# A change to a kernel

A Trainium2 kernel in raw Bass. Each change is traced through the code before it is run; then its result is given, and at the end why.

## The inputs

From the reference program:

~~~python
kernel_name = 'mk_early_fusion_d1_tok_img768_r4_188ae3'
~~~

The reference program's inputs, by name, type and shape:

~~~text
x: float32 [8, 3, 112, 112]
txt: float32 [8, 128, 192]
L0_tok_W: float32 [768, 192]
L0_tok_b: float32 [192]
L0_tok_positions: float32 [1, 192, 14, 14]
L0_tok_cls_embedding: float32 [1, 1, 192]
L0_attn_e: float32 [2, 512, 192]
L0_attn_p: float32 [2, 512, 192]
L0_attn_ln_w: float32 [192]
L0_attn_W_qk: float32 [12, 192]
L0_attn_W_o: float32 [192, 2304]
L0_attn_wte: float32 [50257, 192]
L0_ffn_gate_w: float32 [192, 16]
L0_ffn_gate_b: float32 [16]
L0_ffn_bias: float32 [16]
L0_ffn_Wu: float32 [16, 192, 128]
L0_ffn_bu: float32 [16, 128]
L0_ffn_Wg: float32 [16, 192, 128]
L0_ffn_bg: float32 [16, 128]
L0_ffn_Wd: float32 [16, 128, 192]
L0_ffn_bd: float32 [16, 192]
L0_ffn_sWu: float32 [192, 128]
L0_ffn_sbu: float32 [128]
L0_ffn_sWg: float32 [192, 128]
L0_ffn_sbg: float32 [128]
L0_ffn_sWd: float32 [128, 192]
L0_ffn_sbd: float32 [192]
~~~

## The kernel

This version passes the check below. Parts that the changes do not touch are left out, as marked.

~~~python
import math
from contextlib import ExitStack
import numpy as np
import concourse.bass as bass
from concourse import mybir
F32 = mybir.dt.float32
F32R = mybir.dt.float32r
BF16 = mybir.dt.bfloat16
ALU = mybir.AluOpType
ACT = mybir.ActivationFunctionType
AX = mybir.AxisListType
P = 128
# ... lines 13 to 17 left out
        self.sem, self.base, self.n = sem, 0, 0
# ... lines 19 to 21 left out
    def mark(self, ins):
        ins.then_inc(self.sem, 1)
        self.n += 1
def early_fusion_kernel(nc, x, txt, tok_W, tok_b, tok_pos, tok_cls, ln_w, W_qk, W_o, wte,
                        gate_w, gate_b, bias, experts, bdown, rows, out):
    PAIRS, _, KX, _ = x.shape
    B = 2 * PAIRS
    NTXT, _, E = txt.shape
    NPOS = 49
    NIMG = 1 + NPOS
    S = NIMG + NTXT
    TAIL = S - P
    NH = W_qk.shape[1] // 2
    EB = E - P
    V = wte.shape[0]
    NW, _, WX = experts.shape
    NE = NW - 1
    HID = P
    GRP = 4
    UPB = NH // GRP
    UPP = 2 * UPB
# ... lines 43 to 46 left out
    NCH = NH * E // P
    SCALE = float(E) ** -0.5
    WROWS = V // P
    WR = 14
# ... lines 51 to 54 left out
    NT = 3 * PAIRS
    GT = 4
    NG = NT // GT
    ROWS_OF = [COLS[t % 3][1] for t in range(NT)]
    GROUP = [[(sum(ROWS_OF[GT * g:GT * g + j]), ROWS_OF[GT * g + j]) for j in range(GT)] for g in range(NG)]
    WIDE = [sum(n for _, n in tiles) for tiles in GROUP]
    GW = max(WIDE)
    TG = NE // 2
    TOPK = 4
# ... lines 64 to 69 stand in the diff
        def sb(name, shape, dt=F32):
            return ctx.enter_context(nc.sbuf_tensor(name, shape, dt))
        def sem(name):
            return ctx.enter_context(nc.semaphore(name))
        bank = [ctx.enter_context(nc.psum_tensor(f"bank{n}", [P, 512], F32)) for n in range(8)]
        ident = sb("ident", [P, P])
# ... lines 76 to 82 left out
        shift = sb("shift", [P, 2])
        nreg = sb("nreg", [P, 2])
# ... lines 85 to 99 stand in the diff
                n *= d
# ... lines 101 to 107 stand in the diff
        SIDE = [bank[n][:, 0:2 * P] for n in range(2)]
        SIDE_TAIL = [bank[n][:, 2 * P:2 * P + S] for n in range(2)]
        lnw = sb("lnw", [P, E])
        gwa = sb("gwa", [P, NE])
        gwb = sb("gwb", [P, NE])
# ... lines 113 to 118 stand in the diff
        z = sb("z", [P, 2, 2, E])
        st = sb("st", [P, 4, 6])
# ... lines 121 to 127 left out
        qa = part_of(area_a, 0, P, 2, 3, NH, 64)
        qb = part_of(area_b, 0, P, 2, 3, NH, 64)
# ... lines 130 to 138 stand in the diff
        wbar = sb("wbar", [P, 3, E])
        wrest = sb("wrest", [P, E])
        avg = sb("avg", [P, 2])
        cbc = sb("cbc", [P, E])
        xf = hin[:].rearrange("p b c e -> p (b c e)").rearrange("p (t e) -> p t e", t=NT)
        lg = sb("lg", [P, GT, NE])
        mx = sb("mx", [P, GT])
        sc = sb("sc", [P, GT, NE])
        sel = sb("sel", [P, GT, NE])
        gs = sb("gs", [P, GT, TG])
        top8 = sb("top8", [P, GT, 8])
        above = sb("above", [P, GT, NE])
        tied = sb("tied", [P, GT, NE])
# ... lines 152 to 162 stand in the diff
            return bank[7][:, 0:E] if t == 0 and i < PAIRS - 1 else bank[4][:, t * E:(t + 1) * E]
        def expert_at(e, plain):
            kept, a, o = (area_k, area_a, area_o) if plain else (round_k, round_a, round_o)
            if e < LATE:
                region, at = (kept, e * WX) if e < KEPT else (a, (e - KEPT) * WX)
            else:
                region, at = o, 2 * HID * (NW - WAH0) + (e - LATE) * WX
            return region[:, at:at + WX]
# ... lines 171 to 176 left out
        def wa(e):
            return wx(e)[:, 0:2 * HID].rearrange("p (c k) -> p c k", c=2)
        def wb(e):
            return wx(e)[:, 2 * HID:4 * HID].rearrange("p (c k) -> p c k", c=2)
        def wal(e):
# ... lines 182 to 193 stand in the diff
        wbc = [area_w[:, (8 + r) * GW:(9 + r) * GW] for r in range(RING - 1)] + [area_b[:, 8 * GW:9 * GW]]
        s_const = sem("s_const")
        s_x = [sem(f"s_x{i}") for i in range(PAIRS)]
# ... lines 197 to 200 left out
        s_small2 = sem("s_small2")
# ... lines 202 to 215 left out
        scores_of = [sem("scores_first_two"), sem("scores_last_two")]
# ... lines 217 to 228 left out
        proj_read = sem("proj_read")
# ... lines 230 to 240 left out
        gate_psum = sem("gate_psum")
        nmx_ready = sem("nmx_ready")
# ... lines 243 to 249 stand in the diff
        wbc_in = [sem(f"wbc_in{r}") for r in range(RING)]
# ... lines 251 to 254 left out
        up_ready = sem("up_ready")
# ... lines 256 to 262 stand in the diff
        dve_own = sem("dve_own")
        pool_own = sem("pool_own")
        block = ctx.enter_context(nc.Block())
        @block.sync
        def _(sp):
            TM = P - NIMG
            def text_in(n, b0, b1):
                sp.dma_start(hin[NIMG:P, b0:b1, 0, :], txt[0:TM, b0:b1, :]).then_inc(s_text[n], 16)
                sp.dma_start(hin[0:TAIL, b0:b1, 1, :], txt[TM:NTXT, b0:b1, :]).then_inc(s_text[n], 16)
            sp.dma_start(ximg[:, 0], x[0]).then_inc(s_x[0], 16)
            sp.wait_ge(s_zero, 1)
            text_in(0, 0, 2)
            sp.dma_start(hin[NIMG - 1:NIMG, :, 0, :], tok_cls[0].rearrange("a (c e) -> a c e", c=1)
                         .broadcast_to([1, B, E])).then_inc(s_text[0], 16)
            sp.dma_start(ximg[:, 1], x[1]).then_inc(s_x[1], 16)
            text_in(1, 2, B)
            for i in range(2, PAIRS):
                sp.dma_start(ximg[:, i], x[i]).then_inc(s_x[i], 16)
            for k in range(2):
                sp.dma_start(htail[TAIL * k:TAIL * k + TAIL, :, :], txt[TM:NTXT, k::2, :]).then_inc(s_text[1], 16)
            sp.dma_start(woT[:], W_o).then_inc(s_wo, 16)
            sp.dma_start(gwa[:], gate_w[0:P, :]).then_inc(s_small2, 16)
            sp.dma_start(gwb[:], gate_w[P:2 * P, :]).then_inc(s_small2, 16)
            sp.dma_start(gbb[:], gate_b.rearrange("(a e) -> a e", a=1).broadcast_to([P, NE])).then_inc(s_small2, 16)
            sp.dma_start(rbias[:], bias.rearrange("(a e) -> a e", a=1).broadcast_to([P, NE])).then_inc(s_small2, 16)
            sp.dma_start(bdx[:], bdown).then_inc(s_small2, 16)
            for side in range(2):
                sp.wait_ge(wte_in[side], 8 * NCHUNK)
            for e in range(KEPT):
                sp.dma_start(wx(e), experts[e]).then_inc(w_in[e], 16)
            sp.wait_ge(scores_of[1], UPP * PAIRS)
# ... lines 294 to 301 stand in the diff
                    if m >= RING:
                        sp.wait_ge(weighted, m - RING + 1)
                    sp.dma_start(wbc[m % RING][:, 0:WIDE[g]],
                                 rows[g, e:e + 1, 0:WIDE[g]].broadcast_to([P, WIDE[g]])).then_inc(wbc_in[m % RING], 16)
                    if m == RING - 1:
# ... lines 307 to 314 stand in the diff
        def _(pool):
            own = Tally(pool_own)
            wte_v = wte[0:P * WROWS, :].rearrange("(p c r) e -> c p r e", p=P, r=WR)
            own.mark(pool.memset(ident[:], 0.0))
# ... lines 319 to 361 left out
            pool.memset(wts[:], 1.0).then_inc(s_const, 1)
# ... lines 363 to 376 left out
            pool.wait_ge(scores_of[1], 1)
# ... lines 378 to 389 left out
            def x_low_a(g):
                w = WIDE[g]
                pool.wait_ge(xfT_act, 4 * g + 2)
                pool.tensor_tensor(xal[:, g % 2, 0:w], fa[:, 0:w], xah[:, g % 2, 0:w].bitcast(F32), ALU.subtract).then_inc(x_low, 1)
            def x_low_b(g):
                w = WIDE[g]
                pool.wait_ge(xfT_act, 4 * g + 4)
                pool.tensor_tensor(xbl[:, g % 2, 0:w], fb[:, 0:w], xbh[:, g % 2, 0:w].bitcast(F32), ALU.subtract).then_inc(x_low, 1)
# ... lines 398 to 419 stand in the diff
                        if k == 5:
                            x_low_b(g + 1)
                        if k == 15 and g + 2 < NG:
                            rstd(GT, PAIRS + g + 3)
        @block.scalar
        def _(act):
            act.dma_start(wtok[:], tok_W).then_inc(s_tokw, 16)
            act.dma_start(postab[:], tok_pos).then_inc(s_pos, 16)
            act.dma_start(tokb[:], tok_b.rearrange("(a e) -> a e", a=1).broadcast_to([P, E])).then_inc(s_pos, 16)
            act.dma_start(w2[:], W_qk.rearrange("p (c h) -> p c h", c=2)).then_inc(s_small, 16)
            act.dma_start(lnw[:], ln_w.rearrange("(a e) -> a e", a=1).broadcast_to([P, E])).then_inc(s_small, 16)
            def turn_out(b, bt):
                act.wait_ge(xnT_psum, bt + 1)
                act.activation(xa[:, b, :], bank[7][:, 0:SP], ACT.Copy).then_inc(xnT_ready, 1)
                act.activation(xb[0:64, b, :], bank[7][0:64, SP:2 * SP], ACT.Copy)
                act.activation(xb[64:P, b, :], bank[7][0:64, SP:2 * SP], ACT.Copy).then_inc(xnT_ready, 1)
            def exps(u, U):
                sl = u % 2
                for k in range(2):
# ... lines 439 to 443 left out
                    act.activation(pt[:, sl, k, :], SIDE_TAIL[k], ACT.Exp, bias=nmax[:, sl, 4 + k:5 + k],
                                   accum_out=psums[:, sl, 4 + k:5 + k]).then_inc(exp_of[k], 1)
            def prob_out(u, U):
                act.wait_ge(turned_main, U + 1)
                at = 0 if u < UPB else TAIL
                act.activation(pT0[:, :, at:at + P], bank[2][:, :].rearrange("p (j t) -> p j t", j=GRP),
                               ACT.Copy).then_inc(probT_main, 1)
            def mix_out(u, U):
                g, b = u % UPB, u // UPB
                act.wait_ge(pv_done, 3 * U + 2)
                act.activation(oT[:, 6 * g:6 * g + 2, b * S:(b + 1) * S],
                               bank[4][:, 0:2 * S].rearrange("p (j t) -> p j t", j=2), ACT.Copy).then_inc(ot_act, 1)
# ... lines 456 to 470 left out
            def features_a(g):
                w = WIDE[g]
                act.wait_ge(xfT_psum, 2 * g + 1)
                act.activation(fa[:, 0:w], bank[7][:, 0:w], ACT.Copy).then_inc(xfT_act, 1)
                act.activation(xah[:, g % 2, 0:w], bank[7][:, 0:w], ACT.Copy).then_inc(xfT_act, 1)
            def features_b(g):
                w = WIDE[g]
                act.wait_ge(xfT_psum, 2 * g + 2)
                act.activation(fb[:, 0:w], bank[7][:, 0:w], ACT.Copy).then_inc(xfT_act, 1)
                act.activation(xbh[:, g % 2, 0:w], bank[7][:, 0:w], ACT.Copy).then_inc(xfT_act, 1)
            def exps_of_gates(g):
                act.wait_ge(nmx_ready, g + 1)
                act.activation(sc[:], lg[:], ACT.Exp).then_inc(gexp, 1)
# ... lines 484 to 491 stand in the diff
                if e >= 2:
                    act.wait_ge(wbs_ready, e - 1)
                act.activation(wbt[:, e % 2], wb(e), ACT.Copy, scale=sign[:, 0:1]).then_inc(wh_ready, 1)
            def silu(n, e):
                sl = n % 2
                act.wait_ge(up_ready, n + 1)
                if n >= 2:
                    act.wait_ge(hid_ready, n - 1)
                w = WIDE[n // STEPS]
                act.activation(sil[:, sl, 0:w], bank[sl][:, 0:w], ACT.Silu, bias=bcol(e, 0)).then_inc(silu_ready, 1)
            def pair(i, last):
                U = UPP * i
                for u in range(UPP - 1):
# ... lines 505 to 512 left out
                        turn_out(0, 2 * i + 2)
                    if u == 3 and last:
# ... lines 515 to 520 stand in the diff
                mix_out(4, U + 4)
                prob_out(5, U + 5)
# ... lines 523 to 531 left out
            for i in range(PAIRS - 1):
                pair(i, False)
            pair(PAIRS - 1, True)
# ... lines 535 to 541 stand in the diff
                for k in range(STEPS):
# ... lines 543 to 548 stand in the diff
                        if k == 5:
                            features_b(g + 1)
                        if k == 7:
# ... lines 552 to 559 stand in the diff
                pe.wait_ge(s_x[i], 16)
                for k in range(KX):
                    last = pe.matmul(emb_bank[i][:, 0:E], ximg[:, i, k, :], wtok[:, k, :], start=(k == 0), stop=(k == KX - 1))
# ... lines 563 to 572 left out
            def turn_in(b, bt, i):
                pe.wait_ge(z_ready, 2 * i + b + 1)
                if i == 1:
                    pe.wait_ge(s_hin, PAIRS)
# ... lines 577 to 581 left out
                pe.transpose(bank[7][0:64, SP + P:2 * SP], z[0:64, b, 1, P:E], ident[0:64, 0:64]).then_inc(xnT_psum, 1)
            def scores(u, U):
# ... lines 584 to 595 left out
                for k in range(2):
                    pe.matmul(mains[k], identb[:], cmask[:].rearrange("p (a t) -> p a t", a=1).broadcast_to([P, 2, P]),
                              start=False, stop=False, skip_group_check=True)
                    pe.matmul(SIDE_TAIL[k][:, P:S], identb[:], tmask[:, 0:TAIL], start=False, stop=False,
                              skip_group_check=True)
# ... lines 601 to 604 left out
                for k in range(2):
                    at, side = slice(h + 2 * k, h + 2 * k + 2), ROWS[k]
                    pe.matmul(SIDE_TAIL[k], qb[side, b, 2, at, :].rearrange("p j t -> p (j t)"), xb[side, b, 0:S],
                              start=False, stop=True, skip_group_check=True).then_inc(scores_of[k], 1)
# ... lines 609 to 611 left out
            def turn_probs(u, U):
                sl = u % 2
# ... lines 614 to 622 left out
            def mix(u, U, i):
# ... lines 624 to 627 left out
                if u == 0:
                    if not isinstance(i, int) or i:
                        pe.wait_ge(proj_read, 3 * i)
# ... lines 631 to 643 left out
                for q in range(2):
                    if U:
                        pe.wait_ge(*((ot_act, U) if q == 0 else (ot_dve, 2 * U)))
                    o = bank[4 + q][:, 0:2 * S].rearrange("p (j t) -> p j t", j=2)
                    pe.matmul(o, xn[:, b, 0, 0:P], pT0[:, 2 * q:2 * q + 2, :], start=True, stop=True)
                    pe.matmul(o[:, :, tl], xn[:, b, 1, 0:P], pT1[:, 2 * q:2 * q + 2, :], start=False,
                              stop=True, skip_group_check=True).then_inc(pv_done, 1)
# ... lines 651 to 657 stand in the diff
            def turn_b(g):
                pe.wait_ge(xfT_act, 4 * g + 2)
                for j, (at, n) in enumerate(GROUP[g]):
                    last = pe.transpose(bank[7][:, at:at + n], xf[0:n, GT * g + j, P:2 * P], ident[0:n, 0:n])
                last.then_inc(xfT_psum, 1)
            def gate(g):
                pe.wait_ge(xfT_act, 4 * g + 4)
                for j, (at, n) in enumerate(GROUP[g]):
                    o = bank[7][0:n, j * NE:(j + 1) * NE]
                    pe.matmul(o, fa[:, at:at + n], gwa[:], start=True, stop=False)
                    last = pe.matmul(o, fb[:, at:at + n], gwb[:], start=False, stop=True)
                last.then_inc(gate_psum, 1)
# ... lines 670 to 676 stand in the diff
                if t == 0 and first == 0:
                    pe.wait_ge(ot_act, UPP * i + UPB)
                    pe.wait_ge(ot_dve, 2 * (UPP * i + UPB))
                    if i == PAIRS - 1:
                        pe.wait_ge(ot_act, UPP * PAIRS)
                    else:
                        pe.wait_ge(xnT_ready, 4 * i + 8)
                if t == 1 and first == 0:
                    pe.wait_ge(ot_act, UPP * (i + 1))
                    pe.wait_ge(ot_dve, 2 * UPP * (i + 1))
# ... lines 687 to 713 left out
            def pair(i, last):
# ... lines 715 to 741 left out
                if last:
                    pe.wait_ge(s_small2, 80)
# ... lines 744 to 759 left out
            def products(dst, c, g, e):
# ... lines 761 to 764 left out
                pe.matmul(o, high, xal[:, p, 0:w], start=False, stop=False)
# ... lines 766 to 772 stand in the diff
                    pe.wait_ge(wal_ready, e + 1)
                    pe.wait_ge(wbs_ready, e + 1)
                if e == 0:
                    pe.wait_ge(xfT_act, 4 * g + 4)
                    pe.wait_ge(x_low, 2 * g + 2)
# ... lines 778 to 804 stand in the diff
                        if k == 4:
                            turn_b(g + 1)
                        if k == 5:
# ... lines 808 to 816 stand in the diff
            def link(ins):
                own.mark(ins)
                dve.wait_ge(dve_own, own.at)
# ... lines 820 to 831 left out
            def embeds_out(i):
                dve.wait_ge(s_embps, i + 1)
                for half in range(2):
                    rows = slice(64 * half, 64 * half + NPOS)
                    last = dve.tensor_tensor(hin[0:NPOS, 2 * i + half, 0, :], emb_bank[i][rows, 0:E], postab[rows, :], ALU.add)
                last.then_inc(s_hin, 1)
            def stats_begin(tiles, add, done=()):
# ... lines 839 to 847 left out
                dve.tensor_scalar(ve[:, 0:n], mv[:, 0:n, 1], add, None, ALU.add).then_inc(var_ready, 1)
            def norm_begin(h, done=()):
                stats_begin([h[:, 0, 0, :], h[:, 0, 1, :], h[:, 1, 0, :], h[:, 1, 1, :]], EPS * EPS / (1.0 + EPS), done)
            def norm_end(i, h, batches=range(2)):
                dve.wait_ge(rstd_ready, i + 1)
                for b in batches:
# ... lines 854 to 857 left out
                    dve.tensor_tensor(z[:, b], z[:, b], lnw[:].rearrange("p (a e) -> p a e", a=1)
                                      .broadcast_to([P, 2, E]), ALU.mult).then_inc(z_ready, 1)
# ... lines 860 to 862 left out
            def queries(b, bt, groups=range(UPB)):
                dve.wait_ge(xnT_ready, 2 * bt + 2)
                for g in groups:
# ... lines 866 to 868 left out
                    dve.tensor_tensor(qa[:, b, :, heads, :], keys, scales, ALU.mult).then_inc(qa_ready, 1)
            def maxima(u, U):
                sl = u % 2
                for k in range(2):
                    dve.wait_ge(scores_of[k], U + 1)
# ... lines 874 to 877 left out
            def divide(u, U):
                sl = u % 2
# ... lines 880 to 903 left out
            def residual(i, tiles):
                for t in tiles:
# ... lines 906 to 909 left out
                    dve.scalar_tensor_tensor(out=R[0:n, 3 * i + t, :], in0=src, scalar=nreg[0:n, m:m + 1], in1=old,
                                             op0=ALU.mult, op1=ALU.add).then_inc(proj_read, 1)
# ... lines 912 to 927 left out
            def correct(g):
                dve.wait_ge(proj_read, GT * (g + 1))
# ... lines 930 to 936 left out
            def experts_in(g, part=range(GT)):
                dve.wait_ge(rstd_ready, PAIRS + g + 1)
# ... lines 939 to 946 left out
            def w_stack(e):
                dve.wait_ge(wh_ready, 2 * e + 2)
                dve.scalar_tensor_tensor(out=wbs(e), in0=wb(e), scalar=upper[:, 0:1],
                                         in1=wbt[:, e % 2].bitcast(F32), op0=ALU.mult, op1=ALU.add).then_inc(wbs_ready, 1)
            def weigh(n):
# ... lines 952 to 955 left out
                dve.tensor_tensor(sil[:, n % 2, 0:w], sil[:, n % 2, 0:w], wbc[m % RING][:, 0:w], ALU.mult).then_inc(weighted, 1)
            def fuse(n):
                sl, e = n % 2, n % STEPS
                dve.wait_ge(gt_ready, n + 1)
                if e:
                    dve.wait_ge(weighted, n - n // STEPS)
                else:
                    dve.wait_ge(silu_ready, n + 1)
                if n >= 2:
                    dve.wait_ge(down_done, n - 1)
# ... lines 966 to 976 stand in the diff
            embeds_out(0)
# ... lines 978 to 980 left out
            dve.scalar_tensor_tensor(out=w2[:], in0=w2[:], scalar=SCALE, in1=w2[:], op0=ALU.mult,
                                     op1=ALU.mult).then_inc(s_w2, 1)
# ... lines 983 to 992 left out
            def rows(v, n):
                return v.rearrange("p (t a) -> p t a", a=1).broadcast_to([P, GT, n])
            def softmax_start(i):
                link(dve.tensor_reduce(mx[:], lg[:], AX.X, ALU.max))
                dve.tensor_tensor(lg[:], lg[:], rows(mx[:], NE), ALU.subtract).then_inc(nmx_ready, 1)
            def softmax_end(i):
                dve.wait_ge(gexp, i + 1)
                link(dve.tensor_reduce(mx[:], sc[:], AX.X, ALU.add))
                link(dve.reciprocal(mx[:], mx[:]))
# ... lines 1002 to 1007 stand in the diff
                for t in range(GT):
                    own.mark(dve.max(out=top8[:, t, :], in_=v[:, t, 0:n]))
                dve.wait_ge(dve_own, own.at)
                fourth = top8[:, :, TOPK - 1:TOPK].broadcast_to([P, GT, n])
# ... lines 1012 to 1028 left out
            def keep_groups():
                pairs = above[:, :, 0:TG].rearrange("p t (g a) -> p t g a", a=1).broadcast_to([P, GT, TG, 2])
                link(dve.tensor_tensor(sel[:].rearrange("p t (g a) -> p t g a", a=2),
                                       sel[:].rearrange("p t (g a) -> p t g a", a=2), pairs, ALU.mult))
                link(dve.tensor_scalar(gs[:], above[:, :, 0:TG], -1.0, -NEVER, ALU.add, ALU.mult))
                pairs = gs[:].rearrange("p t (g a) -> p t g a", a=1).broadcast_to([P, GT, TG, 2])
# ... lines 1035 to 1042 stand in the diff
                    divide(u, U + u)
                    maxima(u + 1, U + u + 1)
# ... lines 1045 to 1072 left out
                    if last:
# ... lines 1074 to 1076 left out
                        if u in (1, 2):
                            half = slice(WR // 2 * (u - 1), WR // 2 * u)
                            own.mark(dve.tensor_tensor(wacc[:, 0, half, :], wacc[:, 0, half, :], wacc[:, 1, half, :], ALU.add))
                        if u == 3:
                            part = wacc[:, 0]
                            dve.wait_ge(dve_own, own.at)
                            link(dve.tensor_tensor(part[:, 0:7, :], part[:, 0:7, :], part[:, 7:14, :], ALU.add))
                            dve.tensor_tensor(part[:, 0:3, :], part[:, 0:3, :], part[:, 4:7, :],
                                              ALU.add).then_inc(wsum_ready, 1)
# ... lines 1086 to 1108 left out
                else:
# ... lines 1110 to 1121 left out
                    first_four(sel, NE)
                    first_of_ties(NE)
                    weights_out(0)
                residual(i, range(3) if last else range(2))
# ... lines 1126 to 1131 stand in the diff
                    if k:
                        weigh(n)
                    fuse(n)
# ... lines 1135 to 1141 stand in the diff
                        if k == 6:
                            logits(g + 1)
# ... lines 1144 to 1153 left out
                        if k == 12:
                            first_of_ties(NE)
                            weights_out(g + 1)
                        if k == 14 and g + 2 < NG:
# ... lines 1158 to 1163 stand in the diff
_OUTS = [((128, 12, 192), 'float32')]
def _patches(x):
# ... lines 1166 to 1189 left out
def _experts(Wu, bu, Wg, bg, Wd, sWu, sbu, sWg, sbg, sWd):
    up, gt, dn = [np.concatenate([s[None], w]) for s, w in ((sWu, Wu), (sWg, Wg), (sWd, Wd))]
# ... lines 1192 to 1194 left out
def _tokens(r):
    out = np.zeros((8, 178, 192), r.dtype)
    for b in range(8):
        i, k = b // 2, b % 2
        rows = r[:, 3 * i + k]
# ... lines 1200 to 1202 left out
def kernel(**inputs):
# ... lines 1204 to 1209 left out
    given = {name: _np.asarray(a) for name, a in inputs.items()}
# ... lines 1211 to 1217 stand in the diff
        arrays[f"in_{name}_dram"] = a
        args.append(nc.dram_tensor(f"in_{name}_dram", a.shape, _mybir.dt.from_np(a.dtype), kind="ExternalInput").ap())
    args.append(nc.dram_tensor("gate_rows", [3, 16, 484], _mybir.dt.float32).ap())
    for i, (shape, dtype) in enumerate(_OUTS):
# ... lines 1222 to 1226 left out
~~~

## The check

Each version is built for the chip and then run in the instruction-level simulator with its race detector on. The run must end, and the outputs must be finite and agree with the reference within bounds. A version can fail by a data race, a semaphore race, a deadlock, NaN or inf, wrong values, a read of memory that it has not written, or a refusal by the build. The simulator fills memory that was never written with NaN and refuses most reads of bytes that still belong to an earlier tile.

## Change 1, to the kernel above

~~~diff
--- before.py
+++ after.py
@@ -64,6 +64,8 @@
     ROUTE = 2.5
     KEPT = 8
     WAH0 = 3
+    EARLY = 4
+    WSUM = 81
     RING = 4
     STEPS = NW
     with ExitStack() as ctx:
@@ -85,15 +87,14 @@
         nnreg = sb("nnreg", [P, 2])
         upper = sb("upper", [P, 1])
         sign = sb("sign", [P, 1])
-        wtok = sb("wtok", [P, KX, E])
         postab = sb("postab", [P, E])
         tokb = sb("tokb", [P, E])
         sizes = (("area_a", 2 * NH * SP), ("area_b", 2 * NH * SP), ("area_o", NCH * CW), ("area_w", 2 * WR * E),
-                 ("area_k", KEPT * WX))
+                 ("area_k", KEPT * WX), ("area_t", NCH * E), ("area_e", KX * E), ("area_p", 2 * GRP * P + 4 * S + GRP * S))
         with ExitStack() as plain:
-            area_a, area_b, area_o, area_w, area_k = [plain.enter_context(nc.sbuf_tensor(n, [P, c], F32)) for n, c in sizes]
-        round_a, round_b, round_o, round_w, round_k = [ctx.enter_context(nc.sbuf_tensor(n + "_r", [P, c], F32R))
-                                                       for n, c in sizes]
+            area_a, area_b, area_o, area_w, area_k, area_t, area_e, area_p = [plain.enter_context(nc.sbuf_tensor(n, [P, c], F32)) for n, c in sizes]
+        round_a, round_b, round_o, round_w, round_k, round_t, round_e, round_p = [
+            ctx.enter_context(nc.sbuf_tensor(n + "_r", [P, c], F32R)) for n, c in sizes]
         def part_of(area, at, *shape):
             n = 1
             for d in shape[1:]:
@@ -101,7 +102,8 @@
             names = "abcd"[:len(shape) - 1]
             dims = {c: d for c, d in zip(names, shape[1:])}
             return area[0:shape[0], at:at + n].rearrange(f"p ({' '.join(names)}) -> p {' '.join(names)}", **dims)
-        woT = sb("woT", [P, NCH, E])
+        woT = part_of(area_t, 0, P, NCH, E)
+        wtok = part_of(area_e, 0, P, KX, E)
         w2 = sb("w2", [P, 2, NH])
         w2a, w2b = w2[:, 0], w2[:, 1]
         ROWS = [slice(0, 64), slice(64, P)]
@@ -113,6 +115,7 @@
         gbb = sb("gbb", [P, NE])
         rbias = sb("rbias", [P, NE])
         bdx = sb("bdx", [P, E])
+        bdr = sb("bdr", [P, E], F32R)
         hin = sb("hin", [P, B, 2, E])
         htail = sb("htail", [P, PAIRS, E])
         R = sb("R", [P, NT, E])
@@ -130,9 +133,9 @@
         nmax = sb("nmax", [P, 2, 6])
         psums = sb("psums", [P, 2, 6])
         rsum = sb("rsum", [P, 6])
-        pm = sb("pm", [P, 2, GRP, P])
-        pt = sb("pt", [P, 2, 2, S])
-        pT0 = sb("pT0", [P, GRP, S])
+        pm = part_of(area_p, 0, P, 2, GRP, P)
+        pt = part_of(area_p, 2 * GRP * P, P, 2, 2, S)
+        pT0 = part_of(area_p, 2 * GRP * P + 4 * S, P, GRP, S)
         pT1 = sb("pT1", [P, GRP, TAIL])
         oT = part_of(area_o, 0, P, NCH, CW)
         ximg = area_o[:, 0:PAIRS * KX * P].rearrange("p (i k t) -> p i k t", i=PAIRS, k=KX)
@@ -152,11 +155,13 @@
         room = sb("room", [P, GT])
         PAD = 8
         scan = sb("scan", [P, 2, GT, PAD + NE])
-        wts = sb("wts", [P, NT, NW])
+        wts = sb("wts", [P, GT, 3 * 32])
         emb_bank = [bank[n] for n in (6, 5, 4, 7)]
         LATE = KEPT + area_a.shape[1] // WX
-        def summed(j, n):
-            return bank[4 + j // 2][0:n, j % 2 * E:(j % 2 + 1) * E]
+        def summed_back(j):
+            return bank[6 + j // 2][:, j % 2 * 2 * P:(j % 2 + 1) * 2 * P]
+        def back(half):
+            return bank[6 + half][:, :].rearrange("p (j e) -> p j e", j=2)
         def projected(i, t):
             if t == 2:
                 return bank[5][0:TT, 0:E]
@@ -182,12 +187,22 @@
             return expert_at(e, False)[:, 0:2 * HID].rearrange("p (c k) -> p c k", c=2)
         def wbs(e):
             return expert_at(e, False)[:, 2 * HID:4 * HID].rearrange("p (c k) -> p c k", c=2)
-        def wdn(e):
+        def wd(e):
             return wx(e)[:, 4 * HID:4 * HID + E]
+        def wda_low(e):
+            return expert_at(e, False)[:, 4 * HID:4 * HID + P]
+        def wdh(e):
+            region, at = (round_e, 2 * P * e) if e < EARLY else (round_t, 2 * P * (e - EARLY))
+            return region[:, at:at + 2 * P]
         def bcol(e, c):
             return wx(e)[:, 4 * HID + E + c:4 * HID + E + c + 1]
         wbt = sb("wbt", [P, 2, 2, HID], F32R)
-        sil, hidT, wT = [part_of(area_b, 2 * n * GW, P, 2, GW) for n in range(3)]
+        sil, hidT = [part_of(area_b, 2 * n * GW, P, 2, GW) for n in range(2)]
+        hid_low = part_of(round_b, 2 * GW, P, 2, GW)
+        hid_high = part_of(round_p, 2 * GRP * P, P, 2, GW)
+        wT = area_b[:, 4 * GW:5 * GW]
+        wTr = round_b[:, 5 * GW:6 * GW]
+        summed_a, summed_b = [area_p[:, n * GW:(n + 1) * GW] for n in range(2)]
         fa, fb = [area_b[:, n * GW:(n + 1) * GW] for n in (6, 7)]
         wacc = part_of(area_w, 0, P, 2, WR, E)
         xah, xal, xbh, xbl = [part_of(round_w, 2 * n * GW, P, 2, GW) for n in range(4)]
@@ -243,7 +258,6 @@
         gexp = sem("gexp")
         wts_ready = sem("wts_ready")
         wT_psum = sem("wT_psum")
-        wT_zero = sem("wT_zero")
         wT_ready = sem("wT_ready")
         w_in = [sem(f"w_in{e}") for e in range(NW)]
         wrow_out = sem("wrow_out")
@@ -256,7 +270,18 @@
         gt_ready = sem("gt_ready")
         silu_ready = sem("silu_ready")
         hid_ready = sem("hid_ready")
+        hid_high_ready = sem("hid_high_ready")
+        hid_low_ready = sem("hid_low_ready")
+        wdh_ready = sem("wdh_ready")
+        wdl_ready = sem("wdl_ready")
+        bd_high = sem("bd_high")
+        bd_ready = sem("bd_ready")
+        wT_low = sem("wT_low")
+        biases_in = sem("biases_in")
         down_done = sem("down_done")
+        summed_act = sem("summed_act")
+        summed_dve = sem("summed_dve")
+        turned_back = sem("turned_back")
         out_read = sem("out_read")
         out_done = sem("out_done")
         last_out = sem("last_out")
@@ -294,8 +319,8 @@
             for e in range(KEPT, LATE):
                 sp.dma_start(wx(e), experts[e]).then_inc(w_in[e], 16)
             for g in range(NG):
-                sp.wait_ge(wT_ready, g + 1)
-                sp.dma_start(rows[g, :, 0:WIDE[g]], wT[0:NE, g % 2, 0:WIDE[g]]).then_inc(wrow_out, 16)
+                sp.wait_ge(wT_ready, 2 * g + 1)
+                sp.dma_start(rows[g, :, 0:WIDE[g]], wT[0:NE, 0:WIDE[g]]).then_inc(wrow_out, 16)
                 sp.wait_ge(wrow_out, 16 * (g + 1))
                 for e in range(NE):
                     m = NE * g + e
@@ -307,8 +332,8 @@
                         sp.wait_ge(wo_done, 3 * PAIRS)
                         for late in range(LATE, NW):
                             sp.dma_start(wx(late), experts[late]).then_inc(w_in[late], 16)
-            sp.wait_ge(out_read, NT - 1)
-            sp.dma_start(out[:, NT - GT:NT - 1, :], R[:, NT - GT:NT - 1, :]).then_inc(last_out, 16)
+            sp.wait_ge(out_read, 2 * NG - 1)
+            sp.dma_start(out[:, NT - GT:NT - 2, :], R[:, NT - GT:NT - 2, :]).then_inc(last_out, 16)
             sp.wait_ge(out_done, 16 * (NG - 1))
             sp.wait_ge(last_out, 32)
         @block.gpsimd
@@ -398,22 +423,36 @@
             def w_low(e):
                 pool.wait_ge(wh_ready, 2 * e + 1)
                 pool.tensor_tensor(wal(e), wa(e), wah(e).bitcast(F32), ALU.subtract).then_inc(wal_ready, 1)
+            def down_low(e):
+                pool.wait_ge(wdh_ready, e + 1)
+                pool.tensor_tensor(wdh(e)[:, E:2 * P], wd(e)[:, P:E], wdh(e)[:, P:E].bitcast(F32), ALU.subtract).then_inc(wdl_ready, 1)
+                pool.tensor_tensor(wda_low(e), wd(e)[:, 0:P], wdh(e)[:, 0:P].bitcast(F32), ALU.subtract).then_inc(wdl_ready, 1)
+            def hidden_low(n):
+                sl, w = n % 2, WIDE[n // STEPS]
+                pool.wait_ge(hid_high_ready, n + 1)
+                pool.tensor_tensor(hid_low[:, sl, 0:w], hidT[:, sl, 0:w], hid_high[:, sl, 0:w].bitcast(F32),
+                                   ALU.subtract).then_inc(hid_low_ready, 1)
+            w_low(0)
+            w_low(1)
+            down_low(0)
+            down_low(1)
             rstd(GT, PAIRS + 1)
-            w_low(0)
             x_low_a(0)
-            w_low(1)
             x_low_b(0)
+            w_low(2)
             rstd(GT, PAIRS + 2)
-            w_low(2)
-            pool.wait_ge(scores_of[1], UPP * PAIRS)
-            pool.memset(wT[:], 0.0).then_inc(wT_zero, 1)
+            down_low(2)
+            down_low(3)
             for g in range(NG):
-                if g:
-                    pool.wait_ge(out_read, GT * g)
-                    pool.dma_start(out[:, GT * (g - 1):GT * g, :], R[:, GT * (g - 1):GT * g, :]).then_inc(out_done, 16)
                 for k in range(STEPS):
+                    hidden_low(STEPS * g + k)
+                    if g and k == 2:
+                        pool.wait_ge(out_read, 2 * g)
+                        pool.dma_start(out[:, GT * (g - 1):GT * g, :], R[:, GT * (g - 1):GT * g, :]).then_inc(out_done, 16)
                     if g == 0 and k + WAH0 < NW:
                         w_low(k + WAH0)
+                    if g == 0 and k + EARLY < NW:
+                        down_low(k + EARLY)
                     if g + 1 < NG:
                         if k == 4:
                             x_low_a(g + 1)
@@ -484,8 +523,21 @@
             def rows_out(g):
                 w = WIDE[g]
                 act.wait_ge(wT_psum, g + 1)
-                act.wait_ge(wT_zero, 1)
-                act.activation(wT[0:NW, g % 2, 0:w], bank[7][0:NW, 0:w], ACT.Copy).then_inc(wT_ready, 1)
+                if g:
+                    act.wait_ge(wrow_out, 16 * g)
+                    act.wait_ge(biases_in, g)
+                act.activation(wT[0:WSUM, 0:w], bank[7][0:WSUM, 0:w], ACT.Copy).then_inc(wT_ready, 1)
+                act.activation(wTr[0:WSUM, 0:w], bank[7][0:WSUM, 0:w], ACT.Copy).then_inc(wT_ready, 1)
+            def down_high(e):
+                act.wait_ge(w_in[e], 16)
+                act.activation(wdh(e)[:, 0:E], wd(e), ACT.Copy).then_inc(wdh_ready, 1)
+            def hidden_high(n):
+                sl, w = n % 2, WIDE[n // STEPS]
+                act.wait_ge(hid_ready, n + 1)
+                act.activation(hid_high[:, sl, 0:w], hidT[:, sl, 0:w], ACT.Copy).then_inc(hid_high_ready, 1)
+            def summed_out(g):
+                act.wait_ge(down_done, STEPS * (g + 1))
+                act.activation(summed_a[:, 0:WIDE[g]], bank[4][:, 0:WIDE[g]], ACT.Copy).then_inc(summed_act, 1)
             def w_high(e):
                 act.wait_ge(w_in[e], 16)
                 act.activation(wah(e), wa(e), ACT.Copy).then_inc(wh_ready, 1)
@@ -515,6 +567,8 @@
                         w_high(0)
                     if u == 4 and last:
                         w_high(1)
+                        down_high(0)
+                        down_high(1)
                     if u == 4 and not last:
                         act.wait_ge(xnT_ready, 4 * i + 6)
                         queries_b(0, 2 * i + 2, [0])
@@ -535,7 +589,11 @@
             features_a(0)
             features_b(0)
             w_high(2)
+            down_high(2)
             exps_of_gates(0)
+            down_high(3)
+            act.wait_ge(s_small2, 80)
+            act.activation(bdr[:], bdx[:], ACT.Copy).then_inc(bd_high, 1)
             rows_out(0)
             act.wait_ge(wo_done, 3 * PAIRS)
             for g in range(NG):
@@ -543,6 +601,8 @@
                     silu(STEPS * g + k, k)
                     if g == 0 and k + WAH0 < NW:
                         w_high(k + WAH0)
+                    if g == 0 and k + EARLY < NW:
+                        down_high(k + EARLY)
                     if g + 1 < NG:
                         if k == 4:
                             features_a(g + 1)
@@ -552,8 +612,12 @@
                             exps_of_gates(g + 1)
                         if k == 14:
                             rows_out(g + 1)
-            act.wait_ge(out_read, NT)
-            act.dma_start(out[:, NT - 1, :], R[:, NT - 1, :]).then_inc(last_out, 16)
+                    hidden_high(STEPS * g + k)
+                    if g and k == 0:
+                        summed_out(g - 1)
+            summed_out(NG - 1)
+            act.wait_ge(out_read, 2 * NG)
+            act.dma_start(out[:, NT - 2:NT, :], R[:, NT - 2:NT, :]).then_inc(last_out, 16)
         @block.tensor
         def _(pe):
             def embed(i):
@@ -651,7 +715,8 @@
             def turn_a(g):
                 pe.wait_ge(xf_ready, g + 1)
                 if g:
-                    pe.wait_ge(wT_ready, g)
+                    pe.wait_ge(wT_ready, 2 * g)
+                    pe.wait_ge(out_read, 2 * (g - 1))
                 for j, (at, n) in enumerate(GROUP[g]):
                     last = pe.transpose(bank[7][:, at:at + n], xf[0:n, GT * g + j, 0:P], ident[0:n, 0:n])
                 last.then_inc(xfT_psum, 1)
@@ -670,7 +735,7 @@
             def turn_rows(g):
                 pe.wait_ge(wts_ready, g + 1)
                 for j, (at, n) in enumerate(GROUP[g]):
-                    last = pe.transpose(bank[7][0:NW, at:at + n], wts[0:n, GT * g + j, :], ident[0:n, 0:n])
+                    last = pe.transpose(bank[7][0:3 * 32, at:at + n], wts[0:n, j, :], ident[0:n, 0:n])
                 last.then_inc(wT_psum, 1)
             def project(i, t, first=0, end=NCH):
                 at, n = COLS[t]
@@ -766,7 +831,7 @@
                 pe.matmul(o, low, xah[:, p, 0:w], start=False, stop=False)
                 pe.matmul(o, both, xbh[:, p, 0:w], start=False, stop=False)
                 return pe.matmul(o, both, xbl[:, p, 0:w], start=False, stop=True)
-            def up_gate(n):
+            def up(n):
                 sl, g, e = n % 2, n // STEPS, n % STEPS
                 if g == 0:
                     pe.wait_ge(wh_ready, 2 * e + 2)
@@ -778,27 +843,64 @@
                 if n >= 2:
                     pe.wait_ge(silu_ready, n - 1)
                 products(bank[sl], 0, g, e).then_inc(up_ready, 1)
+            def gate_of(n):
+                sl, g, e = n % 2, n // STEPS, n % STEPS
                 if n >= 2:
                     pe.wait_ge(hid_ready, n - 1)
                 products(bank[2 + sl], 1, g, e).then_inc(gt_ready, 1)
+            def down_high(n):
+                sl, g, e = n % 2, n // STEPS, n % STEPS
+                w = WIDE[g]
+                h, first = hid_high[:, sl, 0:w], e == 0
+                pe.wait_ge(hid_high_ready, n + 1)
+                if g == 0:
+                    pe.wait_ge(wdl_ready, 2 * e + 2)
+                if first and g == 0:
+                    pe.wait_ge(proj_read, 3 * PAIRS)
+                elif first:
+                    pe.wait_ge(summed_act, g)
+                    pe.wait_ge(summed_dve, g)
+                pe.matmul(bank[4][:, 0:w], wdh(e)[:, 0:P], h, start=first, stop=False, skip_group_check=True)
+                pe.matmul(bank[5][:, 0:w], wdh(e)[:, P:2 * P], h, start=first, stop=False, skip_group_check=True)
+                pe.matmul(bank[4][:, 0:w], wda_low(e), h, start=False, stop=False, skip_group_check=True)
+            def down_low(n):
+                sl, g, e = n % 2, n // STEPS, n % STEPS
+                w = WIDE[g]
+                h, last = hid_low[:, sl, 0:w], e == STEPS - 1
+                pe.wait_ge(hid_low_ready, n + 1)
+                pe.matmul(bank[4][:, 0:w], wdh(e)[:, 0:P], h, start=False, stop=last, skip_group_check=True)
+                pe.matmul(bank[5][:, 0:w], wdh(e)[:, P:2 * P], h, start=False, stop=last,
+                          skip_group_check=True).then_inc(down_done, 1)
             def down_biases(g):
-                pe.wait_ge(wT_ready, g + 1)
-                pe.wait_ge(*((out_read, GT * g) if g else (proj_read, 3 * PAIRS)))
-                for j, (at, n) in enumerate(GROUP[g]):
-                    pe.matmul(summed(j, n), wT[:, g % 2, at:at + n], bdx[:], start=(j % 2 == 0), stop=False, skip_group_check=True)
-            def down(n):
-                sl, g, e = n % 2, n // STEPS, n % STEPS
-                pe.wait_ge(hid_ready, n + 1)
-                for j, (at, rows_) in enumerate(GROUP[g]):
-                    last = pe.matmul(summed(j, rows_), hidT[:, sl, at:at + rows_], wdn(e), start=False,
-                                     stop=(e == STEPS - 1), skip_group_check=True)
-                last.then_inc(down_done, 1)
-            up_gate(0)
+                w = WIDE[g]
+                if g == 0:
+                    pe.wait_ge(bd_ready, 1)
+                pe.wait_ge(wT_ready, 2 * g + 2)
+                pe.wait_ge(wT_low, g + 1)
+                pe.matmul(bank[4][:, 0:w], bdr[0:WSUM, 0:P], wTr[0:WSUM, 0:w], start=False, stop=False, skip_group_check=True)
+                pe.matmul(bank[5][0:64, 0:w], bdr[0:WSUM, P:E], wTr[0:WSUM, 0:w], start=False, stop=False,
+                          skip_group_check=True).then_inc(biases_in, 1)
+            def turn_back(g):
+                pe.wait_ge(wT_ready, 2 * min(g + 2, NG))
+                pe.wait_ge(summed_act, g + 1)
+                pe.wait_ge(summed_dve, g + 1)
+                for j, (at, _) in enumerate(GROUP[g]):
+                    o = summed_back(j)
+                    pe.transpose(o[:, 0:P], summed_a[:, at:at + P], ident[:])
+                    last = pe.transpose(o[:, P:2 * P], summed_b[:, at:at + P], ident[:])
+                    if j % 2:
+                        last.then_inc(turned_back, 1)
+            up(0)
+            gate_of(0)
             for g in range(NG):
                 for k in range(STEPS):
                     n = STEPS * g + k
                     if n + 1 < STEPS * NG:
-                        up_gate(n + 1)
+                        up(n + 1)
+                    if n:
+                        down_low(n - 1)
+                    if n + 1 < STEPS * NG:
+                        gate_of(n + 1)
                     if g + 1 < NG:
                         if k == 3:
                             turn_a(g + 1)
@@ -808,9 +910,13 @@
                             gate(g + 1)
                         if k == 13:
                             turn_rows(g + 1)
-                    if k == 0:
+                    down_high(n)
+                    if k == 0 and g:
+                        turn_back(g - 1)
+                    if k == 1:
                         down_biases(g)
-                    down(n)
+            down_low(STEPS * NG - 1)
+            turn_back(NG - 1)
         @block.vector
         def _(dve):
             own = Tally(dve_own)
@@ -966,11 +1072,20 @@
                 w = WIDE[n // STEPS]
                 dve.scalar_tensor_tensor(out=hidT[:, sl, 0:w], in0=bank[2 + sl][:, 0:w], scalar=bcol(e, 1),
                                          in1=sil[:, sl, 0:w], op0=ALU.add, op1=ALU.mult).then_inc(hid_ready, 1)
+            def summed_out(g):
+                dve.wait_ge(down_done, STEPS * (g + 1))
+                dve.tensor_copy(summed_b[:, 0:WIDE[g]], bank[5][:, 0:WIDE[g]]).then_inc(summed_dve, 1)
+            def row_lows(g):
+                w = WIDE[g]
+                dve.wait_ge(wT_ready, 2 * g + 2)
+                dve.tensor_tensor(wTr[64:WSUM, 0:w], wT[64:WSUM, 0:w], wTr[64:WSUM, 0:w].bitcast(F32),
+                                  ALU.subtract).then_inc(wT_low, 1)
             def finish(g):
-                dve.wait_ge(down_done, STEPS * (g + 1))
-                for j, (_, n) in enumerate(GROUP[g]):
-                    tile = R[0:n, GT * g + j, :]
-                    dve.tensor_tensor(tile, summed(j, n), tile, ALU.add).then_inc(out_read, 1)
+                for half in range(2):
+                    dve.wait_ge(turned_back, 2 * g + half + 1)
+                    tiles = R[:, GT * g + 2 * half:GT * g + 2 * half + 2, :]
+                    link(dve.tensor_tensor(tiles, back(half)[:, :, 0:E], tiles, ALU.add))
+                    dve.tensor_tensor(tiles[:, :, P:E], back(half)[:, :, E:2 * P], tiles[:, :, P:E], ALU.add).then_inc(out_read, 1)
             dve.wait_ge(s_text[0], 48)
             for t in (1, 3):
                 own.mark(dve.bn_stats(st[:, t, :], hin[:, t // 2, 1, :]))
@@ -1002,6 +1117,7 @@
                 link(dve.tensor_tensor(sc[:], sc[:], rows(mx[:], NE), ALU.mult))
                 link(dve.tensor_tensor(sel[:], sc[:],
                                        rbias[:].rearrange("p (a e) -> p a e", a=1).broadcast_to([P, GT, NE]), ALU.add))
+                own.mark(dve.tensor_scalar(sc[:], sc[:], ROUTE, None, ALU.mult))
                 link(dve.tensor_reduce(gs[:], sel[:].rearrange("p t (g a) -> p t g a", a=2), AX.X, ALU.add))
             def first_four(v, n):
                 a, c = above[:, :, 0:n], tied[:, :, 0:n]
@@ -1035,8 +1151,12 @@
                 link(dve.tensor_tensor(sel[:].rearrange("p t (g a) -> p t g a", a=2),
                                        sel[:].rearrange("p t (g a) -> p t g a", a=2), pairs, ALU.add))
             def weights_out(g):
-                dve.scalar_tensor_tensor(out=wts[:, GT * g:GT * g + GT, 0:NE], in0=above[:], scalar=ROUTE, in1=sc[:],
-                                         op0=ALU.mult, op1=ALU.mult).then_inc(wts_ready, 1)
+                if g:
+                    dve.wait_ge(wT_psum, g)
+                def thrice(v):
+                    return v[:].rearrange("p t (r e) -> p t r e", r=1).broadcast_to([P, GT, 3, NE])
+                dve.tensor_tensor(wts[:].rearrange("p t (r e) -> p t r e", r=3)[:, :, :, 0:NE], thrice(above), thrice(sc),
+                                  ALU.mult).then_inc(wts_ready, 1)
             def pair(i, last, norms, sums=False):
                 U = UPP * i
                 for u in range(UPP - 1):
@@ -1126,6 +1246,9 @@
             for i in range(PAIRS - 1):
                 pair(i, False, i + 2 < PAIRS, i + 2 == PAIRS)
             pair(PAIRS - 1, True, False)
+            dve.wait_ge(bd_high, 1)
+            dve.tensor_tensor(bdr[32:64, :], bdx[32:64, :], bdr[32:64, :].bitcast(F32), ALU.subtract).then_inc(bd_ready, 1)
+            row_lows(0)
             for g in range(NG):
                 for k in range(STEPS):
                     n = STEPS * g + k
@@ -1135,7 +1258,11 @@
                     if g == 0 and k + WAH0 < NW:
                         w_stack(k + WAH0)
                     if k == 0 and g:
+                        summed_out(g - 1)
+                    if k == 1 and g:
                         finish(g - 1)
+                    if k == 16 and g + 1 < NG:
+                        row_lows(g + 1)
                     if g + 1 < NG:
                         if k in (1, 2):
                             experts_in(g + 1, (2 * k - 2, 2 * k - 1))
@@ -1158,6 +1285,7 @@
                             correct(g + 2)
                         if k == 15 and g + 2 < NG:
                             statistics(g + 2)
+            summed_out(NG - 1)
             finish(NG - 1)
 _INS = ['x', 'txt', 'L0_tok_W', 'L0_tok_b', 'L0_tok_positions', 'L0_tok_cls_embedding', 'L0_attn_ln_w', 'L0_attn_W_qk',
         'L0_attn_W_o', 'L0_attn_wte', 'L0_ffn_gate_w', 'L0_ffn_gate_b', 'L0_ffn_bias', 'experts', 'bdown']
@@ -1211,7 +1339,8 @@
     ffn = {name[len('L0_ffn_'):]: a for name, a in given.items() if name.startswith('L0_ffn_')}
     given['experts'] = _experts(*[ffn[n] for n in ('Wu', 'bu', 'Wg', 'bg', 'Wd', 'sWu', 'sbu', 'sWg', 'sbg', 'sWd')])
     given['bdown'] = _np.zeros((P, 192), _np.float32)
-    given['bdown'][0:17] = _np.concatenate([ffn['bd'], ffn['sbd'][None]])
+    for part in range(3):
+        given['bdown'][32 * part:32 * part + 17] = _np.concatenate([ffn['bd'], ffn['sbd'][None]])
     given['L0_ffn_gate_w'] = _np.concatenate([ffn['gate_w'], _np.zeros((64, 16), _np.float32)])
     for name in _INS:
         a = _np.ascontiguousarray(_LAID[name](given[name]) if name in _LAID else given[name])
~~~

### Trace

1. Hunks, in order.
 - EARLY=4 and WSUM=81 are new. area_t (NCH·E), area_e (KX·E) and area_p now hold woT, wtok, pm, pt and pT0. bdr is new.
 - wts becomes [P,4,96]. summed_back/back use banks 6 and 7. wd, wda_low, wdh, hid_low, hid_high, wT, wTr, summed_a and summed_b are new views.
 - wT_zero goes and eleven semaphores come. SP waits 2g+1 on wT_ready and 5 on out_read.
 - Pool gains down_low and hidden_low, with reordered w_low/rstd. ACT gains down_high, hidden_high, summed_out and a doubled rows_out.
 - PE splits up_gate, runs transposed down products in banks 4 and 5, then turn_back. DVE gains summed_out, row_lows, a new finish, and sc scaled in place. The host repeats bdown at rows 0, 32 and 64.

2. Sizes. Units 0..5 per pair give UPB=3 and NH=12, so NCH=18. Tile rows 128,128,100 give WIDE = 484,484,456 and GW=484. area_t is 3456 columns, and wdh(4..16) needs 13·256=3328. area_e is 6·192=1152, and wdh(0..3) needs 1024. area_p is 1024+712+712=2448; hid_high ends at 1024+968=1992, and the summed pair ends at 968. All fit. SBUF growth is bdr 768 bytes plus wts 1536−816=720 bytes; the rest only moves.

3. Does wdh overwrite live weights? ACT writes wdh(0) over wtok in the last pair, after score results that PE issued behind every embed. wdh(4) onwards covers woT, and ACT passes `act.wait_ge(wo_done, 3 * PAIRS)` before the loop. Closed.

4. wda_low(e) is columns 512:640 of the expert's own region, the same bytes as wd(e)[:,0:P]. Pool computes it elementwise in place after `pool.wait_ge(wdh_ready, e + 1)`. The first subtraction reads 640:704, which is disjoint. bcol at 704 is untouched. PE waits `wdl_ready, 2 * e + 2`, and both ACT and Pool go in ascending e.

5. hid_low at 2GW of round_b has the bytes of hidT. Is that overlap harmful? hidden_low(n) waits hid_high_ready n+1, so ACT has read hidT; Pool then subtracts in place. fuse(n) rewrites the slot only after `down_done, n - 1`, i.e. after down_low(n−2), which had waited for hid_low. hid_high(n−2) was read by down_high(n−2), earlier on PE than down_low(n−2). MATMULs complete in program order on TensorE, as the Trainium skill's TensorE page says, so one increment covers both.

6. Product values. Bank 4 gets high·high, low·high and high·low for columns 0:128. Bank 5 has high parts of 128:192 in partitions 0–63 and low parts in 64–127. finish adds back[:, :, 0:E], then E:2P into P:E, with a link between. Complete.

7. Accumulation bits. down_high at e=0 has start=True on each bank over all 128 partitions and w columns; later products use start=False. The bias product at k=1 comes after down_high(1). By the Trainium skill's PSUM page, first_mm clears the bits of a bank × quadrants only, so banks 4 and 5 do not disturb each other. For g=0 the proj_read wait covers old readers; for g>0 summed_act and summed_dve do.

8. Biases. Transposed rows 0:81 hold weights at 0..16, 32..48 and 64..80; the gaps hold 1.0 from the memset against zero bdown rows. bdr[32:64] becomes the low bias, wTr[64:81] the low weight. s_small2 has five DMAs, 80. down_biases waits bd_ready, wT_ready 2g+2 and wT_low. The DVE operands start at partition 32 or 64 together.

9. wT reuse. rows_out(1) waits wrow_out 16 (SP's DMA has read it) and biases_in 1. The latter follows wT_low 1, so row_lows(0) has finished too. SP issues rows 0 after wT_ready 1, so no cycle.

10. wts reuse. weights_out(1) waits wT_psum 1, so turn_rows(0) has read it. Output [4,3,16] with strides 96, 32, 1 and inputs with a zero stride are three free dimensions, the same rank as the existing group products. The in-place `sc` scaling is marked, and the next link waits for it; sel was computed before. The product remains above·2.5·sc.

11. Banks 6 and 7. turn_back(0), in g=1 at k=0, waits wT_ready 4, after both copies of rows_out(1). turn_back(1) waits 6, turn_back(2) waits 6. turn_a(2), g=1 at k=3, waits out_read 2: finish(0) ran at k=1. turn_back(2) rewrites bank 6 after summed_dve 3, behind finish(1) in the strict FIFO of VectorE.

12. turn_back reads 128 columns from each `at`. Groups 0 and 1 end at 356+128=484, all written. Group 2 has w=456, so 456..483 are group 1's numbers: initialised, and only in rows that carry no token. finish also reads R rows 100..127 of short tiles. Are they written? The earlier version already stored all partitions of those tiles to the output, which must be finite; the writer is left out, and residual's overwrite had to follow it.

13. Loop dependencies at n=17. PE: up(18) waits silu 17; down_low(16) waits hid_low 17; gate_of(18) waits hid_ready 17; down_high(17) waits hid_high 18 and the two summed copies. ACT: silu(17), hidden_high(17), summed_out(0) on down_done 17. DVE: fuse(17) needs down_done 16, then summed_out. down_done 17 comes from down_low(16), before PE's blocking wait. No cycle. At k=1 finish(0) waits turned_back, issued at PE k=0.
 - First trip: down_high(0) waits hid_high 1 and wdl_ready 2, both reachable.
 - Last trip: down_low(50), down_done 51, then copies, turn_back(2), out_read 6. SP waits 5, ACT 6; last_out reaches 32, out_done 32.

14. Pool now does w_low(0), w_low(1) and down_low(0), down_low(1) before rstd(PAIRS+1). Could DVE hold back ACT's u=4 work while waiting for rstd? DVE produces wsum_ready only at u=3, the input to the correction. DVE does divide(4) and maxima(5) at the head of u=4, which is what ACT there needs. The exact place of experts_in(0) is left out; the visible order shows no cycle. w_low(2) before rstd(PAIRS+2) needs only w_stack(0), and experts_in(1) is at k=1 of the loop.

15. The removed Pool wait on scores_of guarded only the wT memset. rows_out now writes those bytes after waiting wT_psum, behind all scores on PE. All 81 rows come from the transpose, so no zeroing is needed.

16. Nothing traced fails. The riskiest access is the bank 7 reuse by turn_back, closed by `pe.wait_ge(wT_ready, 2 * min(g + 2, NG))` and turn_a's out_read wait. The unseen part of the last pair leaves a small deadlock risk. The forecast is a pass.

Verdict before the run: it passes the check (chance of passing: 81 in 100).

### Result

The version passed the check. It also gave the right result on a Trainium2 chip.

## Why change 1 passed

A near version failed with a data race:

~~~text
RaceCondition: Serialization hazard (Pool instruction with Q7 core 2 reading SBUF partitions 32-47 then Pool instruction with Q7 core 0 reading SBUF partitions 32-47): the earlier instruction is Pool instruction #79 and engine Pool is only synchronized with Pool instructions through #71 when the current instruction issues; two Q7 cores both reading, or both writing, the same 16 SBUF partitions at the same time can corrupt data and hang the Pool engine (seen on trn2 hardware). Make the Pool engine wait for the earlier instruction's completion before it issues the current one.
Earlier instruction:
[cut]
~~~

From that version to this one (the hunks that bear on the fault; one other is left out):

~~~diff
--- before.py
+++ after.py
@@ -433,9 +433,4 @@
                 pool.tensor_tensor(hid_low[:, sl, 0:w], hidT[:, sl, 0:w], hid_high[:, sl, 0:w].bitcast(F32),
                                    ALU.subtract).then_inc(hid_low_ready, 1)
-            def row_lows(g):
-                w = WIDE[g]
-                pool.wait_ge(wT_ready, 2 * g + 2)
-                pool.tensor_tensor(wTr[64:WSUM, 0:w], wT[64:WSUM, 0:w], wTr[64:WSUM, 0:w].bitcast(F32),
-                                   ALU.subtract).then_inc(wT_low, 1)
             w_low(0)
             w_low(1)
@@ -449,7 +444,4 @@
             down_low(2)
             down_low(3)
-            pool.wait_ge(bd_high, 1)
-            pool.tensor_tensor(bdr[32:64, :], bdx[32:64, :], bdr[32:64, :].bitcast(F32), ALU.subtract).then_inc(bd_ready, 1)
-            row_lows(0)
             for g in range(NG):
                 for k in range(STEPS):
@@ -467,6 +459,4 @@
                         if k == 5:
                             x_low_b(g + 1)
-                        if k == 14:
-                            row_lows(g + 1)
                         if k == 15 and g + 2 < NG:
                             rstd(GT, PAIRS + g + 3)
@@ -1086,4 +1076,9 @@
                 dve.wait_ge(down_done, STEPS * (g + 1))
                 dve.tensor_copy(summed_b[:, 0:WIDE[g]], bank[5][:, 0:WIDE[g]]).then_inc(summed_dve, 1)
+            def row_lows(g):
+                w = WIDE[g]
+                dve.wait_ge(wT_ready, 2 * g + 2)
+                dve.tensor_tensor(wTr[64:WSUM, 0:w], wT[64:WSUM, 0:w], wTr[64:WSUM, 0:w].bitcast(F32),
+                                  ALU.subtract).then_inc(wT_low, 1)
             def finish(g):
                 for half in range(2):
@@ -1252,4 +1247,7 @@
                 pair(i, False, i + 2 < PAIRS, i + 2 == PAIRS)
             pair(PAIRS - 1, True, False)
+            dve.wait_ge(bd_high, 1)
+            dve.tensor_tensor(bdr[32:64, :], bdx[32:64, :], bdr[32:64, :].bitcast(F32), ALU.subtract).then_inc(bd_ready, 1)
+            row_lows(0)
             for g in range(NG):
                 for k in range(STEPS):
@@ -1264,4 +1262,6 @@
                     if k == 1 and g:
                         finish(g - 1)
+                    if k == 16 and g + 1 < NG:
+                        row_lows(g + 1)
                     if g + 1 < NG:
                         if k in (1, 2):
~~~

The easiest place to break was the choice of engine for the new low-part subtractions that start past partition 0. `bdr[32:64, :]` starts at partition 32 and `wTr[64:WSUM, 0:w]` at 64. Both now run on the Vector engine: `dve.tensor_tensor(bdr[32:64, :], ...)` after `dve.wait_ge(bd_high, 1)`, and `row_lows` under `dve`.

The near version issued them from Pool. Q7 cores are counted from the operand's start partition. In an instruction starting at 0, core 2 holds partitions 32-47; in one starting at 32, core 0 does. The message names that shift: core 2 reading 32-47, then core 0 reading 32-47, with Pool synchronized only through #71 while #79 is the earlier instruction. The pair is likely a full-partition subtraction of `down_low`, printed just above, and the `bdr` one. `pool.wait_ge(bd_high, 1)` orders ACT's copy, not earlier Pool work.

The rule for two reading cores comes from the message. The Trainium skill's GPSIMD page says consecutive Pool instructions are no barrier between cores, and describes stale reads of another core's writes. The Pool compute added in the passing version covers all partitions from 0, so each core keeps its own. `row_lows` on Pool, starting at 64, has the same shape; no message shows it (not run alone).

The trace in hindsight. The forecast was right. Steps 5, 8, 9, 11 and 13 carry it: byte reuse, bias rows, bank reuse and the wait chains hold on recount.

Step 14 is false in "needs only w_stack(0)". `w_low(2)` waits `wh_ready` 5, which is the first increment of `w_high(2)`, printed before its `act.wait_ge(wbs_ready, e - 1)`. It needs ACT to reach that copy, not `w_stack(0)`.

The trace never examined which Q7 cores hold which partitions. Step 8 noted that the Vector operands start together at 32 or 64, but not why those subtractions stay off Pool.

Step 12's writer of the short tiles' rows, step 14's order before the loop and step 2's KX of 6 rested on left-out lines; the pass settles the deadlock and finiteness doubts for these inputs.

To carry over. When a change adds Pool compute on a partition slice that does not start where neighbouring Pool operands start, work out which Q7 core holds each 16 partitions in both, and look for a wait on the earlier Pool instruction's own completion.
